# # Start-up weight loads and the final layer-norm pipeline: split decay and injection weight load, early sigmoid table, alternating normalisation buffers, and last lot shared between two engines

A Trainium2 kernel in raw Bass, reviewed for correctness before it was run.

## The reference

~~~python
import numpy as np
import jax
import jax.numpy as jnp
def _softmax(x, axis=-1):
    return jax.nn.softmax(x, axis=axis)
def _gelu(x):
    return jax.nn.gelu(x, approximate=True)
def _silu(x):
    return jax.nn.silu(x)
def _sigmoid(x):
    return jax.nn.sigmoid(x)
def _layernorm(x, axis=-1, eps=1e-05):
    m = jnp.mean(x, axis=axis, keepdims=True)
    v = jnp.var(x, axis=axis, keepdims=True)
    return (x - m) / jnp.sqrt(v + eps)
def _scatter_add(tgt, idx, src, axis=0):
    return tgt.at[idx].add(src)
def _segment_sum(src, seg, n):
    return jax.ops.segment_sum(src, seg, n)
kernel_name = 'mk_seq_postln_d1_jaxref_r4_0c1eed'
def setup_inputs(seed: int=0):
    np.random.seed(seed)
    _w = jnp.asarray
    def _L0_attn_setup():
        import jax, jax.numpy as jnp
        import numpy as np
        B, T, D = (8, 1024, 256)
        LN_EPS = 1e-05
        def _diagonal_ssm_layer(x, Wd, bd, Wi, bi, gamma, beta):
            decays = jax.nn.sigmoid(jnp.einsum('btd,de->bte', x, Wd) + bd)
            inj = jnp.einsum('btd,de->bte', x, Wi) + bi
            def step(h, di):
                d, i = di
                h = d * h + i
                return (h, h)
            h0 = jnp.zeros((x.shape[0], x.shape[2]), dtype=x.dtype)
            _, states = jax.lax.scan(step, h0, (decays.transpose(1, 0, 2), inj.transpose(1, 0, 2)))
            states = states.transpose(1, 0, 2)
            mean = jnp.mean(states, axis=-1, keepdims=True)
            var = jnp.var(states, axis=-1, keepdims=True)
            normed = (states - mean) * jax.lax.rsqrt(var + LN_EPS) * gamma + beta
            return normed + x
        key = jax.random.key(seed)
        k0, k1, k2 = jax.random.split(key, 3)
        scale = 0.02
        x = jax.random.normal(k0, (B, T, D), dtype=jnp.float32)
        Wd = jax.random.normal(k1, (D, D), dtype=jnp.float32) * scale
        bd = jnp.full((D,), 1.4, dtype=jnp.float32)
        Wi = jax.random.normal(k2, (D, D), dtype=jnp.float32) * scale
        bi = jnp.zeros((D,), dtype=jnp.float32)
        gamma = jnp.ones((D,), dtype=jnp.float32)
        beta = jnp.zeros((D,), dtype=jnp.float32)
        return {'x': x, 'Wd': Wd, 'bd': bd, 'Wi': Wi, 'bi': bi, 'gamma': gamma, 'beta': beta}
    _L0_attn_in = _L0_attn_setup()
    def _L0_ffn_setup():
        import jax, jax.numpy as jnp
        import numpy as np
        E, K = (8, 4)
        B, S, D = (4, 256, 256)
        H = D * 2 * 4 // 3
        def _swiglu(u, w1, w2, w3):
            h = jnp.einsum('...d,hd->...h', u, w1)
            v = jnp.einsum('...d,hd->...h', u, w2)
            return jnp.einsum('...h,dh->...d', jax.nn.sigmoid(h) * h * v, w3)
        key = jax.random.key(seed)
        ks = jax.random.split(key, 9)
        std = 0.02
        return {'x': jax.random.normal(ks[0], (B, S, D), jnp.float32), 'Wg': jax.random.normal(ks[1], (E, D), jnp.float32) * std, 'routing_bias': jnp.zeros((E,), jnp.float32), 'W1': jax.random.normal(ks[2], (E, H, D), jnp.float32) * std, 'W2': jax.random.normal(ks[3], (E, H, D), jnp.float32) * std, 'W3': jax.random.normal(ks[4], (E, D, H), jnp.float32) * std, 'Ws1': jax.random.normal(ks[5], (H, D), jnp.float32) * std, 'Ws2': jax.random.normal(ks[6], (H, D), jnp.float32) * std, 'Ws3': jax.random.normal(ks[7], (D, H), jnp.float32) * std}
    _L0_ffn_in = _L0_ffn_setup()
    _d = {'L0_attn_x': _L0_attn_in['x'], 'L0_attn_Wd': _L0_attn_in['Wd'], 'L0_attn_bd': _L0_attn_in['bd'], 'L0_attn_Wi': _L0_attn_in['Wi'], 'L0_attn_bi': _L0_attn_in['bi'], 'L0_attn_gamma': _L0_attn_in['gamma'], 'L0_attn_beta': _L0_attn_in['beta'], 'L0_ffn_Wg': _L0_ffn_in['Wg'], 'L0_ffn_routing_bias': _L0_ffn_in['routing_bias'], 'L0_ffn_W1': _L0_ffn_in['W1'], 'L0_ffn_W2': _L0_ffn_in['W2'], 'L0_ffn_W3': _L0_ffn_in['W3'], 'L0_ffn_Ws1': _L0_ffn_in['Ws1'], 'L0_ffn_Ws2': _L0_ffn_in['Ws2'], 'L0_ffn_Ws3': _L0_ffn_in['Ws3']}
    _x0 = _d['L0_attn_x']
    _d['L0_attn_x'] = jax.random.normal(jax.random.fold_in(jax.random.key(seed), 1), (2, 2048, 256), dtype=_x0.dtype)
    del _x0
    return _d
def reference(L0_attn_x, L0_attn_Wd, L0_attn_bd, L0_attn_Wi, L0_attn_bi, L0_attn_gamma, L0_attn_beta, L0_ffn_Wg, L0_ffn_routing_bias, L0_ffn_W1, L0_ffn_W2, L0_ffn_W3, L0_ffn_Ws1, L0_ffn_Ws2, L0_ffn_Ws3):
    def _L0_attn_ref(x, Wd, bd, Wi, bi, gamma, beta):
        import jax, jax.numpy as jnp
        import numpy as np
        B, T, D = (8, 1024, 256)
        LN_EPS = 1e-05
        def _diagonal_ssm_layer(x, Wd, bd, Wi, bi, gamma, beta):
            decays = jax.nn.sigmoid(jnp.einsum('btd,de->bte', x, Wd) + bd)
            inj = jnp.einsum('btd,de->bte', x, Wi) + bi
            def step(h, di):
                d, i = di
                h = d * h + i
                return (h, h)
            h0 = jnp.zeros((x.shape[0], x.shape[2]), dtype=x.dtype)
            _, states = jax.lax.scan(step, h0, (decays.transpose(1, 0, 2), inj.transpose(1, 0, 2)))
            states = states.transpose(1, 0, 2)
            mean = jnp.mean(states, axis=-1, keepdims=True)
            var = jnp.var(states, axis=-1, keepdims=True)
            normed = (states - mean) * jax.lax.rsqrt(var + LN_EPS) * gamma + beta
            return normed + x
        return _diagonal_ssm_layer(x, Wd, bd, Wi, bi, gamma, beta)
    def _L0_ffn_ref(x, Wg, routing_bias, W1, W2, W3, Ws1, Ws2, Ws3):
        import jax, jax.numpy as jnp
        import numpy as np
        E, K = (8, 4)
        B, S, D = (4, 256, 256)
        H = D * 2 * 4 // 3
        def _swiglu(u, w1, w2, w3):
            h = jnp.einsum('...d,hd->...h', u, w1)
            v = jnp.einsum('...d,hd->...h', u, w2)
            return jnp.einsum('...h,dh->...d', jax.nn.sigmoid(h) * h * v, w3)
        gate = jnp.einsum('bsd,ed->bse', x, Wg) + routing_bias
        _, top_idx = jax.lax.top_k(gate, K)
        mask = jax.nn.one_hot(top_idx, E, dtype=gate.dtype).sum(-2)
        masked_gate = jnp.where(mask > 0, gate, -jnp.inf)
        probs = jax.nn.softmax(masked_gate, axis=-1)
        weights = probs * mask
        out = _swiglu(x, Ws1, Ws2, Ws3)
        h1 = jnp.einsum('bsd,ehd->ebsh', x, W1)
        h2 = jnp.einsum('bsd,ehd->ebsh', x, W2)
        eo = jnp.einsum('ebsh,edh->ebsd', jax.nn.sigmoid(h1) * h1 * h2, W3)
        out = out + jnp.einsum('ebsd,bse->bsd', eo, weights)
        return out
    x = L0_attn_x
    x = _layernorm(x + _L0_attn_ref(x, L0_attn_Wd, L0_attn_bd, L0_attn_Wi, L0_attn_bi, L0_attn_gamma, L0_attn_beta), axis=-1)
    x = _layernorm(x + _L0_ffn_ref(x, L0_ffn_Wg, L0_ffn_routing_bias, L0_ffn_W1, L0_ffn_W2, L0_ffn_W3, L0_ffn_Ws1, L0_ffn_Ws2, L0_ffn_Ws3), axis=-1)
    return x
_drawn_inputs = setup_inputs
def setup_inputs(seed=0):
    import zlib
    import numpy as np
    out = dict(_drawn_inputs(seed))
    spreads = {'L0_attn_bd': (1.399999976158142, 0.2),
     'L0_attn_bi': (0.0, 0.1),
     'L0_attn_gamma': (1.0, 0.2),
     'L0_attn_beta': (0.0, 0.1),
     'L0_ffn_routing_bias': (0.0, 0.8)}
    factors = {'L0_ffn_Wg': 5.618,
     'L0_ffn_W1': 4.065,
     'L0_ffn_W2': 3.999,
     'L0_ffn_W3': 4.004,
     'L0_ffn_Ws1': 3.615,
     'L0_ffn_Ws2': 3.563,
     'L0_ffn_Ws3': 3.561}
    for name, (base, spread) in spreads.items():
        noise = np.random.default_rng([zlib.crc32(name.encode()), seed]).standard_normal(out[name].shape)
        drawn = base * np.exp(spread * noise) if base else spread * noise
        out[name] = jnp.asarray(drawn.astype(out[name].dtype))
    for name, factor in factors.items():
        out[name] = (out[name] * factor).astype(out[name].dtype)
    return out
~~~

## The kernel before

This version passed the check below.

Parts that the change does not touch are left out, as marked.

~~~python
from contextlib import ExitStack
import numpy as np
import concourse.bass as bass
from concourse import mybir
P = 128
ALU = mybir.AluOpType
ACT = mybir.ActivationFunctionType
F32 = mybir.dt.float32
F16 = mybir.dt.float16
U32 = mybir.dt.uint32
AX_X = mybir.AxisListType.X
I32 = mybir.dt.int32
LN_EPS = 1e-5
TT = 512
JT = TT // P
TB = 256
JB = TB // P
XS = 16.0
WS = 64.0
def dims(H, D):
    full = H // P
    rem = H - full * P
    return full, rem, D // P
class Tally:
    def __init__(self, eng, sem, per_turn=0, turn=0):
        self.eng, self.sem, self.base, self.n = eng, sem, turn * per_turn, 0
    def add(self, ins):
        self.n += 1
        return ins.then_inc(self.sem, 1)
    def wait(self):
        self.eng.wait_ge(self.sem, self.base + self.n)
def build(nc, xT, x_tok, small, wpack, out):
    E1 = wpack.shape[0]
    E = E1 - 1
    K = 4
    N, D = x_tok.shape
    B = 2
    H = 682
    FC, REM, KD = dims(H, D)
    NC = FC + 1
    NT = N // P
    NSTEP = N // TT
    AHEAD = 2
    EARLY = NSTEP - AHEAD
    NS = N // TB
    S1 = 9
    S2 = NS - S1
    NR = K * N // TB + E
    MW = KD * (2 * FC + 1) * P
    DW = NC * D
    HVS = 4
    SLOTS = 3
    GS = 2
    FIELD_BITS = 7
    FIELD = 1 << FIELD_BITS
    R2 = 64
    BIG = 32768.0
    GW = E + K
    CHOSEN = 3.0e38
    PAST = -3.0e38
    EARLY_TILES = NT - JT
    EARLY_CHOSEN = 8
    OG, OB, OR, OC, OGW = 0, D, 2 * D, 2 * D + E, 2 * D + E + 4
    OW = OGW + KD * E
    SM = OW + 2 * KD * D
    NG = K * N // P + E
    assert small.shape[1] == SM and KD == 2 and B == 2 and JB == 2 and NG * P < BIG
    assert HVS == 4 and NC == 6
    assert NT < FIELD and NR < FIELD and (NG + 1) * FIELD ** 2 < 1 << 24
    OWN = [[], [0, 1], [2], [3], [4], [], [5, 6]]
    EXTRA = [0, 2, 2, 3, 2, 0, 0]
    assert OWN[-1]
    assert len(EXTRA) == S2 and sum(EXTRA) == S1 and sorted(sum(OWN, [])) == list(range(S2))
    RW = D + E
    xs = nc.dram_tensor("rows_by_place", [NG * P, RW], F32, kind="Internal").ap()
    xs_values = xs[:, 0:D].bitcast(F16)
    ctx = ExitStack()
    with ctx:
        def sb(name, shape, dt):
            return ctx.enter_context(nc.sbuf_tensor(name, shape, dt))
        def sem(name):
            return ctx.enter_context(nc.semaphore(name))
        sm = sb("sm", [P, SM], F32)
        ident = sb("ident", [P, P], F32)
        tri = sb("tri", [P, P], F16)
# ... lines 86 to 92 left out
        y_weights = y_rows[:, :, D:RW]
        work = sb("work", [P, 13, KD * TT], F32)
        def kt(n):
            return work[:, n, :].rearrange("p (k t) -> p k t", k=KD)
        def jd(n):
            return work[:, n, :].rearrange("p (j d) -> p j d", j=JT)
# ... lines 99 to 101 left out
        SETW = (MW + DW) // (KD * TT) + 1
# ... lines 103 to 105 left out
        half_beta = sb("half_beta", [P, D], F32)
        stat = sb("stat", [P, 8, 6], F32)
        mv1 = [sb(f"mv1{b}", [P, JT, 2], F32) for b in range(B)]
        mv2 = [sb(f"mv2{b}", [P, JT, 2], F32) for b in range(B)]
# ... lines 110 to 141 left out
        wa, w3 = zip(*[weight_set(f) for f in
                       [work[:, w * SETW:(w + 1) * SETW, :].rearrange("p n f -> p (n f)").bitcast(F16)
                        for w in range(2)] + [wshared]])
        SH = 2
        xb = ([sb(f"xb{n}", [P, 2 * KD, TB], F16) for n in range(2)]
              + [sb(f"xb_odd{n}", [P, 2 * KD, TB], F16) for n in range(2)]
              + [sb(f"xb_half{n}", [P, 2 * KD, P], F16) for n in range(2)])
        sil = sb("sil", [P, SLOTS, TB], F32)
        g32 = sb("g32", [P, SLOTS, TB], F32)
        g_hi = sb("g_hi", [P, NC, TB], F16)
        g_lo = sb("g_lo", [P, FC, TB], F16)
        eb = sb("eb", [P, JB, D], F32)
        row_weights = ([sb(f"row_weights{n}", [P, JB, E], F32) for n in range(2)]
                       + [sb(f"row_weights_odd{n}", [P, JB, E], F32) for n in range(2)]
                       + [sb(f"row_weights_half{n}", [P, 1, E], F32) for n in range(2)])
        nmv = sb("nmv", [P, 8, 2], F32)
        nv = sb("nv", [P, 8], F32)
        nr = sb("nr", [P, 8], F32)
        na = sb("na", [P, 8], F32)
        nb = sb("nb", [P, 8], F32)
        psA = ctx.enter_context(nc.psum_tensor("psA", [P, 4, 512], F32))
        psB = ctx.enter_context(nc.psum_tensor("psB", [P, 2, 512], F32))
        psC = ctx.enter_context(nc.psum_tensor("psC", [P, 2, 512], F32))
        small_loaded = sem("small_loaded")
        wdi_loaded = sem("wdi_loaded")
        passed = sem("passed")
        xT_loaded = [sem(f"xT_loaded{b}") for b in range(B)]
        x_loaded = [sem(f"x_loaded{b}") for b in range(B)]
        weights_loaded = sem("weights_loaded")
        bases_written = sem("bases_written")
        consts_ready = sem("consts_ready")
        pool_steps = sem("pool_steps")
        convert_steps = sem("convert_steps")
        products_ready = sem("products_ready")
        products_read = sem("products_read")
        table_loaded = sem("table_loaded")
        dve_steps = sem("dve_steps")
        u_filled = [sem(f"u_filled{b}") for b in range(B)]
        half_beta_ready = sem("half_beta_ready")
        shared_high_ready = sem("shared_high_ready")
# ... lines 182 to 221 left out
        down_read = sem("down_read")
        rows_stored = sem("rows_stored")
        rows_gathered = [sem(f"rows_gathered{q}") for q in range(GS)]
        lot_ready = sem("lot_ready")
        norm_steps = sem("norm_steps")
        groups_normed = sem("groups_normed")
        out_stored = sem("out_stored")
        block = ctx.enter_context(nc.Block())
        gamma = sm[:, OG:OG + D]
        beta = sm[:, OB:OB + D]
        rb = sm[:, OR:OR + E]
        bd = sm[:, OC:OC + 2]
        bi = sm[:, OC + 2:OC + 4]
        wg = sm[:, OGW:OGW + KD * E]
        wdi = sm[:, OW:OW + 2 * KD * D].rearrange("p (w k e) -> p w k e", w=2, k=KD)
        NCONST = 14
        steps = range(NSTEP)
        MP = MW // 4
        pieces = [(a * MP, MP) for a in range(4)] + [(MW, DW // 2), (MW + DW // 2, DW // 2)]
        UP_PIECES = 4
        def parts_of(w, a, m):
            return [(wa[w][:, i, a:a + m] if a < MW else w3[w][:, i, a - MW:a - MW + m]) for i in range(2)]
        def whole(a, m):
            return m if a + m < MW + DW else m - D
        def tok(s):
            return (s % B) * (N // B) + s // B * TT
        def counted(eng, sem_, value):
            eng.wait_ge(sem_, value)
            eng.sem_inc(passed, 1)
        def one_row(ap, t):
            return ap[:, bass.ds(t, 1), :].rearrange("p a d -> p (a d)")
# ... lines 253 to 255 left out
        def expert_row(eng, e):
            word = eng.value_load(blocks[0:1, bass.ds(e, 1)], min_val=1, max_val=(NG + 1) * FIELD ** 2 - 1)
            groups = eng.snap(word & (FIELD - 1), min_val=1, max_val=NT)
            first = eng.snap((word >> FIELD_BITS) & (FIELD - 1), min_val=0, max_val=NR)
            group = eng.snap(word >> (2 * FIELD_BITS), min_val=0, max_val=NG) if eng in moves_rows else None
            return eng.snap(groups >> 1), eng.snap(groups & 1), first, group
        def pair_rows(eng, p):
            if eng in moves_rows:
# ... lines 264 to 266 left out
            n = [eng.snap((word >> FIELD_BITS) & (FIELD - 1), min_val=1, max_val=NT),
                 eng.snap(word >> (2 * FIELD_BITS), min_val=1, max_val=NT)]
            return [(eng.snap(n[0] >> 1), eng.snap(n[0] & 1), first, None),
                    (eng.snap(n[1] >> 1), eng.snap(n[1] & 1), eng.snap(first + ((n[0] + 1) >> 1)), None)]
        def early_slot(i):
            return (S1 - i) % 2
        def late_slot(i):
            return 2 if (i - S1) % 2 == 0 else 0
        def expert_blocks(eng, w, row, run):
# ... lines 276 to 278 left out
            def rows_from(n):
                return None if group is None else group + JB * n
            with eng.If(double > 0):
                with eng.Fori(0, double) as i:
                    for slot in range(2):
                        run(TB, first + (2 * i + slot), rows_from(2 * i + slot), slot)
            with eng.If(odd > 0):
                done = eng.snap(2 * double)
                run(TB, eng.snap(first + done), None if group is None else eng.snap(group + JB * done), 2 + w)
            with eng.If(half > 0):
                run(P, eng.snap(first + full), None if group is None else eng.snap(group + JB * full), 4 + w)
        def blocks_until(eng, e):
            full, half, first, _ = expert_row(eng, e)
            return eng.snap(eng.snap(first + full) + half)
        FINISH = [[S1 + q for q in OWN[i]] + list(range(sum(EXTRA[:i]), sum(EXTRA[:i + 1]))) for i in range(S2)]
        LOTS = [i for i in range(S2) if FINISH[i]]
        ORDER = []
        for i in range(S2):
            ORDER += [q for q in dict.fromkeys([S1 + i] + FINISH[i]) if q not in ORDER]
        assert sorted(ORDER) == list(range(NS))
        def experts(eng, run, first=None):
            for p in range(E // 2):
                pair = pair_rows(eng, p)
                for w in range(2):
                    if first:
                        first(2 * p + w)
                    expert_blocks(eng, w, pair[w], lambda T, b, group, slot: run(w, T, b, group, slot))
        @block.sync
        def _(sp):
            sp.dma_start(sm[:, OW:SM], small[:, OW:SM]).then_inc(wdi_loaded, 16)
            spare = K * N
            def fill_spare():
                sp.wait_ge(consts_ready, NCONST)
                sp.dma_start(xs[spare:NG * P, :].rearrange("(n p) d -> p n d", p=P),
                             zeros[:, :].unsqueeze(1).to_broadcast([P, NG - spare // P, RW])).then_inc(spare_filled, 16)
            def room_for(b):
                if not isinstance(b, int):
                    counted(sp, xb_loaded, 48 * b)
                    counted(sp, up_ready, NC * (b - 1))
                    return
                if b > 0:
                    sp.wait_ge(xb_loaded, 48 * b)
                if b > 1:
                    sp.wait_ge(up_ready, NC * (b - 1))
            def load_shared(b, i, slot):
                room_for(b)
                for j in range(JB):
                    sp.dma_start_transpose(out=xb[slot][:, :, j * P:(j + 1) * P],
                                           in_=one_row(y_values, JB * i + j)).then_inc(xb_loaded, 16)
                sp.sem_inc(xb_loaded, 16)
            def load_turned(s):
                if s >= B:
                    sp.wait_ge(products_ready, 4 * (s - B) + 4)
                sp.dma_start(xt[s % B], xT[:, :, tok(s):tok(s) + TT]).then_inc(xT_loaded[s % B], 16)
            def fill_residual(s):
                if s >= B:
                    sp.wait_ge(first_normed, s - B + 1)
                sp.dma_start(u[s % B], half_beta[:, :].unsqueeze(1).to_broadcast([P, JT, D]))\
                    .then_inc(u_filled[s % B], 16)
            def step_of(i):
                return B * (i % (NS // B) // JB) + i // (NS // B)
            load_turned(0)
            sp.dma_start(sm[:, 0:OW], small[:, 0:OW]).then_inc(small_loaded, 16)
            load_turned(1)
            load_turned(2)
            sp.wait_ge(half_beta_ready, 1)
            fill_residual(0)
            fill_residual(1)
            for s in steps:
                if B <= s + 1 < NSTEP:
                    fill_residual(s + 1)
                if s + AHEAD + 1 < NSTEP:
                    load_turned(s + AHEAD + 1)
                if s == 1:
                    fill_spare()
                if s == EARLY:
                    sp.wait_ge(y_low_ready, step_of(0) + 1)
                    load_shared(0, 0, early_slot(0))
            for i in range(1, S1):
                sp.wait_ge(y_low_ready, step_of(i) + 1)
                load_shared(i, i, early_slot(i))
            sp.wait_ge(blocks_ready, 1)
            def load_rows(T, b, group, slot):
                room_for(S1 + b)
                J = T // P
                for j in range(J):
                    r0 = nc.s_assert_within(sp.snap((group + j) * P), 0, (NG - 1) * P)
                    sp.dma_start_transpose(out=xb[slot][:, :, j * P:(j + 1) * P], in_=xs_values[bass.ds(r0, P), :])\
                        .then_inc(xb_loaded, 16)
                if J < JB:
                    sp.sem_inc(xb_loaded, 16)
                counted(sp, down_read, S1 + b)
                r0 = nc.s_assert_within(sp.snap(group * P), 0, (NG - J) * P)
                sp.dma_start(row_weights[slot][:, :, :],
                             xs[bass.ds(r0, T), D:RW].rearrange("(j p) e -> p j e", p=P)).then_inc(xb_loaded, 16)
            for e in range(E):
                if e < K:
                    for i in range(2):
                        sp.wait_ge(scattered[e][i], 16 * NT // 2)
                sp.wait_ge(pads_written[e], 16)
                expert_blocks(sp, e % 2, expert_row(sp, e), load_rows)
            r = blocks_until(sp, E - 1)
            for i in range(S1, NS):
                load_shared(r + i, i, late_slot(i))
        @block.gpsimd
        def _(pool):
# ... lines 385 to 452 left out
            for s in steps:
# ... lines 454 to 457 left out
                if s == len(pieces):
                    pool.wait_ge(shared_low_ready, len(pieces) + 1)
                    fetch(1)
            def convert_step(t, n, w, i):
# ... lines 462 to 487 left out
            def pad_rows(e):
                pool.indirect_dma_start(
                    out=xs, out_offset=bass.IndirectOffsetOnAxis(ap=pad_at[:, e:e + 1], axis=0),
                    in_=zeros[:, :], in_offset=None, bounds_check=NG * P - 1, oob_is_err=False)\
                    .then_inc(pads_written[e], 16)
            def scatter(k, overlapped=0, beside=None):
                for n in range(NT):
                    if n > 1 and (n < overlapped or overlapped and n % 2 == 0):
# ... lines 496 to 498 left out
                    pool.indirect_dma_start(
                        out=xs, out_offset=bass.IndirectOffsetOnAxis(ap=place[:, k, n:n + 1], axis=0),
                        in_=y_rows[:, n, :], in_offset=None).then_inc(scattered[k][n % 2], 16)
                    if beside:
                        beside(n)
# ... lines 504 to 515 left out
            pad_rows(0)
            pool.wait_ge(first_low_ready, len(pieces) + 1)
            fetch(2)
            pool.wait_ge(blocks_ready, 1)
# ... lines 520 to 531 left out
            def gather(k, n):
# ... lines 533 to 536 left out
                pool.indirect_dma_start(
                    out=y_sum[:, n, :], out_offset=None, in_=xs,
                    in_offset=bass.IndirectOffsetOnAxis(ap=place[:, k, n:n + 1], axis=0), compute_op=ALU.add)\
                    .then_inc(rows_gathered[q], 16)
                turn[0] += 1
            def combine(k):
                if k == 0:
                    pool.wait_ge(down_read, S1 + 1)
                order = range(NT) if k < K - 1 else [n for q in ORDER for n in range(q * JB, (q + 1) * JB)]
                for n in order:
                    gather(k, n)
            for e in range(E):
                done = blocks_until(pool, e)
                if 1 <= e < E - 2:
                    counted(pool, down_ready, done + S1)
                    convert(e + 3, e % 2)
                    if e + 4 <= E:
                        fetch(e + 4)
                if e >= E - K:
                    counted(pool, rows_stored, done * 16 + 16)
                    combine(e - (E - K))
        @block.scalar
        def _(act):
            act.wait_ge(small_loaded, 16)
            def acts(s, ms=range(KD)):
                b = s % B
                if s >= B:
                    act.wait_ge(states_ready, 2 * (s - B) + 2)
                for m in ms:
                    act.wait_ge(products_ready, 4 * s + 2 * m + 1)
                    act.activation(dec[b][:, m, :], psA[:, 2 * m, :], ACT.Sigmoid, bias=bd[:, m:m + 1])\
                        .then_inc(products_read, 1)
                    act.wait_ge(products_ready, 4 * s + 2 * m + 2)
                    act.activation(inj[b][:, m, :], psA[:, 2 * m + 1, :], ACT.Identity, bias=bi[:, m:m + 1])\
                        .then_inc(products_read, 1)
            def normed(s):
                b = s % B
                g0 = tok(s) // P
                act.wait_ge(rstd2_ready, s + 1)
                for j in range(JT):
                    last = act.activation(y[:, g0 + j, :], zr[b][:, j, :], ACT.Identity,
                                          scale=rs2[b][:, j:j + 1], bias=nb2[b][:, j:j + 1])
                last.then_inc(y_ready, 1)
                act.wait_ge(y_ready, s + 1)
                act.activation(y_hl[:, g0:g0 + JT, 0, :], y[:, g0:g0 + JT, :], ACT.Copy, scale=XS)\
                    .then_inc(y_high_ready, 1)
            def turned(s):
                act.wait_ge(yT_turned, s + 1)
                act.activation(yT, psC[:, :, :], ACT.Copy).then_inc(yT_ready, 1)
            def shared_high(i):
                a, m = pieces[i]
                if i == 0:
                    act.wait_ge(weights_loaded, 16)
                act.activation(parts_of(SH, a, m)[0], stage[:, a:a + m], ACT.Copy, scale=WS)\
                    .then_inc(shared_high_ready, 1)
            for s in range(AHEAD):
                acts(s)
            for s in steps:
# ... lines 595 to 600 left out
                if s + AHEAD < NSTEP:
                    acts(s + AHEAD, [1])
                if s < len(pieces):
                    shared_high(s)
            def last_rows():
                normed(NSTEP - 1)
                turned(NSTEP - 1)
            def ffn_block(g, T=TB, ahead=None, beside=None):
                def silu(c):
                    act.wait_ge(up_ready, NC * g + c + 1)
                    act.wait_ge(gated_ready, NC * g + c + 1 - SLOTS + HVS)
                    n = P if c < FC else REM
                    r0 = 0 if c < FC else R2
                    act.activation(sil[r0:r0 + n, c % SLOTS, 0:T], psA[0:n, c % HVS, 0:T], ACT.Silu,
                                   scale=1.0 / (XS * WS)).then_inc(silu_ready, 1)
                def high(c):
                    act.wait_ge(gated_ready, NC * g + c + 1 + HVS)
# ... lines 618 to 635 left out
            def expert_rows(e, T, b, group, slot):
# ... lines 637 to 640 left out
                J = T // P
                for j in range(J):
                    last = act.activation(eb[:, j, :], psB[:, j, 0:D], ACT.Copy,
                                          scale=row_weights[slot][:, j, e:e + 1])
                last.then_inc(down_read, 1)
                act.wait_ge(down_read, b + S1 + 2)
                r0 = nc.s_assert_within(act.snap(group * P), 0, (NG - J) * P)
                act.dma_start(xs[bass.ds(r0, T), 0:D].rearrange("(j p) d -> p j d", p=P), eb[:, 0:J, :])\
                    .then_inc(rows_stored, 16)
            def first_high(i):
                a, m = pieces[i]
                if i == 0:
                    act.wait_ge(weights_loaded, 32)
                    act.wait_ge(states_ready, 2 * NSTEP)
                act.activation(parts_of(0, a, m)[0], stage[:, a:a + m], ACT.Copy, scale=WS)\
                    .then_inc(first_high_ready, 1)
            ffn_block(0, ahead=last_rows)
            ffn_block(1)
            act.wait_ge(shifted_ready, 1)
            act.activation(ex[:, :, :], ex[:, :, :], ACT.Exp).then_inc(exps_ready, 1)
            act.activation(nmv[:, 0, 0:2], bd, ACT.Silu).then_inc(table_loaded, 1)
            act.wait_ge(table_loaded, 1)
            for g in range(2, S1):
                ffn_block(g, beside=lambda c: first_high(2 * (g - 2) + (c == 3)) if g < 5 and c in (1, 3) else None)
            act.wait_ge(blocks_ready, 1)
            for e in range(E):
                expert_blocks(act, e % 2, expert_row(act, e),
                              lambda T, b, group, slot: expert_rows(e, T, b, group, slot))
            r = blocks_until(act, E - 1)
            stored = [0]
            def norm_groups(lot, part, parts):
                if part == 0:
                    act.wait_ge(lot_ready, lot + 1)
                groups = list(enumerate(q * JB + j for q in FINISH[LOTS[lot]] for j in range(JB)))
                for a, n in groups[part * len(groups) // parts:(part + 1) * len(groups) // parts]:
                    act.activation(y[:, n, :], y[:, n, :], ACT.Identity, scale=nr[:, a:a + 1], bias=nb[:, a:a + 1])\
                        .then_inc(groups_normed, 1)
            def store(lot):
                act.wait_ge(groups_normed, JB * sum(len(FINISH[i]) for i in LOTS[:lot + 1]))
                pairs = FINISH[LOTS[lot]]
                for run in [[q for q in pairs if q >= S1], [q for q in pairs if q < S1]]:
                    if run:
                        q, m = run[0], len(run)
                        act.dma_start(out[q * TB:(q + m) * TB, :].rearrange("(j p) d -> p j d", p=P),
                                      y[:, q * JB:(q + m) * JB, :]).then_inc(out_stored, 16)
                        stored[0] += 1
            for i in range(S2):
                lot = LOTS.index(i - 2) if i - 2 in LOTS else None
                ffn_block(r + S1 + i, beside=None if lot is None else lambda c: norm_groups(lot, c, NC - 1))
                if lot is not None:
                    store(lot)
            for lot in [n for n, i in enumerate(LOTS) if i >= S2 - 2]:
                norm_groups(lot, 0, 1)
                store(lot)
            act.wait_ge(out_stored, 16 * stored[0])
        @block.tensor
        def _(pe):
            pe.wait_ge(wdi_loaded, 16)
            def products(s, ms=range(KD)):
                b = s % B
                pe.wait_ge(xT_loaded[b], 16 * (s // B) + 16)
                for m in ms:
                    for w in range(2):
                        q = 2 * m + w
                        if s:
                            pe.wait_ge(products_read, 4 * (s - 1) + q + 1)
                        for k in range(KD):
                            last = pe.matmul(psA[:, q, :], wdi[:, w, k, m * P:(m + 1) * P], xt[b][:, k, :],
                                             start=(k == 0), stop=(k == KD - 1))
                        last.then_inc(products_ready, 1)
            def states(s):
                b = s % B
                pe.wait_ge(states_ready, 2 * s + 2)
                for h in range(2):
                    if s:
                        pe.wait_ge(states_read, 2 * (s - 1) + h + 1)
                    for j in range(2):
                        for m in range(KD):
                            t0 = (2 * h + j) * P
                            last = pe.transpose(psB[:, h, j * D + m * P:j * D + (m + 1) * P],
                                                st[b][:, m, t0:t0 + P], ident[:, :])
                    last.then_inc(states_turned, 1)
            def y_turned(s):
                g0 = tok(s) // P
                pe.wait_ge(y_ready, s + 1)
                if s:
                    pe.wait_ge(logits_ready, s)
                for k in range(KD):
                    for j in range(JT):
                        last = pe.transpose(psC[:, k, j * P:(j + 1) * P], y[:, g0 + j, k * P:(k + 1) * P], ident[:, :])
                last.then_inc(yT_turned, 1)
            def gates(s):
                pe.wait_ge(yT_ready, s + 1)
                for j in range(JT):
                    for k in range(KD):
                        last = pe.matmul(psC[:, 0, j * E:(j + 1) * E], yT[:, k, j * P:(j + 1) * P],
                                         wg[:, k * E:(k + 1) * E], start=(k == 0), stop=(k == KD - 1))
                last.then_inc(logits_summed, 1)
            def ranks():
# ... lines 740 to 743 left out
            def up(w, g, chunks, T=TB, slot=0):
                W = wa[w][:, :, :].rearrange("p s (k c n) -> p s k c n", k=KD, n=P)
                def side(dst, ci):
                    for k in range(KD):
                        for n, (ws, xs_) in enumerate([(0, 0), (0, 1), (1, 0)]):
                            last = pe.matmul(dst, W[:, ws, k, ci, :], xb[slot][:, KD * xs_ + k, 0:T],
                                             start=(k == 0 and n == 0), stop=(k == KD - 1 and n == 2))
                    return last
                pe.wait_ge(xb_loaded, 48 * g + 48)
# ... lines 753 to 759 left out
            def down(w, g, T=TB):
# ... lines 761 to 775 left out
                last.then_inc(down_ready, 1)
            def ffn_block(w, g, T=TB, slot=0, between=None):
                up(w, g, range(NC), T, slot)
                if between:
# ... lines 780 to 808 left out
            pe.wait_ge(states_read, 2 * NSTEP)
            pe.wait_ge(shared_low_ready, len(pieces) + 1)
            down(SH, 0)
            pe.wait_ge(logits_ready, NSTEP)
# ... lines 813 to 816 left out
            experts(pe, lambda w, T, b, group, slot: ffn_block(w, b + S1, T, slot),
                    first=lambda e: pe.wait_ge(weight_set_ready, e) if e else pe.wait_ge(first_low_ready, len(pieces) + 1))
            r = blocks_until(pe, E - 1)
            for i in range(S1, NS):
                ffn_block(SH, r + i, slot=late_slot(i))
        @block.vector
        def _(dve):
# ... lines 824 to 836 left out
            def first_norm(s):
# ... lines 838 to 844 left out
                for j in range(JT):
                    ins = dve.bn_aggr(mv1[b][:, j, :], stat[:, j, :])
                ins.then_inc(moments1_ready, 1)
                dve.wait_ge(moments1_ready, s + 1)
                if s >= B:
                    dve.wait_ge(y_ready, s - B + 1)
                for j in range(JT):
                    ins = dve.scalar_tensor_tensor(zr[b][:, j, :], psB[:, j // 2, (j % 2) * D:(j % 2 + 1) * D],
                                                   mv1[b][:, j, 0:1], gamma, ALU.subtract, ALU.mult)
                    if j % 2:
                        ins.then_inc(states_read, 1)
                if s + 1 < NSTEP:
                    scan(s + 1, 1)
# ... lines 858 to 862 left out
                for j in range(JT):
                    ins = dve.scalar_tensor_tensor(zr[b][:, j, :], zr[b][:, j, :], rs1[b][:, j:j + 1], u[b][:, j, :],
                                                   ALU.mult, ALU.add)
                ins.then_inc(first_normed, 1)
                dve.wait_ge(first_normed, s + 1)
                if s:
# ... lines 869 to 873 left out
                for j in range(JT):
                    ins = dve.bn_aggr(mv2[b][:, j, :], stat[:, JT + j, :])
                ins.then_inc(moments2_ready, 1)
            def low_rows(s):
                g0 = tok(s) // P
# ... lines 879 to 1005 left out
            def first_low(i):
# ... lines 1007 to 1014 left out
                if full < m:
                    dve.scalar_tensor_tensor(lo[0:R2, full:m], stage[0:R2, a + full:a + m], WS, hi[0:R2, full:m],
                                             ALU.mult, ALU.subtract).then_inc(first_low_ready, 1)
            def ffn_block(g, T=TB, beside=None, later=None):
                def gated(c):
                    dve.wait_ge(gated_low_ready, NC * g + c + 1)
# ... lines 1021 to 1042 left out
            def add_shared(g, i):
                dve.wait_ge(down_ready, g + 1)
                for j in range(JB):
                    n = i * JB + j
                    ins = dve.scalar_tensor_tensor(one(y, n), psB[:, j, 0:D], 1.0 / WS, one(y, n), ALU.mult, ALU.add)
                ins.then_inc(down_read, 1)
            t = Tally(dve, dve_steps)
            for s, m in ((0, 0), (0, 1), (1, 0)):
                scan(s, m)
            for s in steps:
# ... lines 1053 to 1055 left out
                if s + 2 < NSTEP:
                    scan(s + 2, 0)
                if 1 <= s <= len(pieces):
                    shared_low(s - 1)
            logits(NSTEP - 2)
# ... lines 1061 to 1078 left out
            add_shared(2, 2)
            ffn_block(3, beside=sizes, later=2)
            add_shared(3, 3)
            ffn_block(4, later=4)
            add_shared(4, 4)
            for g in range(5, S1):
                ffn_block(g)
                add_shared(g, g)
            dve.wait_ge(blocks_ready, 1)
            experts(dve, lambda w, T, b, group, slot: ffn_block(b + S1, T))
            r = blocks_until(dve, E - 1)
            t = Tally(dve, norm_steps)
            def finish(lot, pairs):
                groups = [y[:, q * JB + j, :] for q in pairs for j in range(JB)]
                m = len(groups)
                if lot:
                    dve.wait_ge(groups_normed, JB * sum(len(FINISH[i]) for i in LOTS[:lot]))
                for j in range(m):
                    ins = dve.bn_stats(stat[:, j, :], groups[j])
                t.add(ins)
                t.wait()
                for j in range(m):
                    ins = dve.bn_aggr(nmv[:, j, :], stat[:, j, :])
                t.add(ins)
                t.wait()
                v, r_, a, mean = nv[:, 0:m], nr[:, 0:m], na[:, 0:m], nmv[:, 0:m, 0]
                t.add(dve.tensor_scalar(v, nmv[:, 0:m, 1], LN_EPS, None, ALU.add))
                t.wait()
                t.add(dve.tensor_single_scalar(a.bitcast(I32), v.bitcast(I32), 1, ALU.logical_shift_right))
                t.wait()
                t.add(dve.tensor_scalar(r_.bitcast(I32), a.bitcast(I32), -1.0, float(0x5f3759df), ALU.mult, ALU.add))
                for _ in range(3):
                    t.wait()
                    t.add(dve.tensor_tensor(a, r_, r_, ALU.mult))
                    t.wait()
                    t.add(dve.scalar_tensor_tensor(a, a, -0.5, v, ALU.mult, ALU.mult))
                    t.wait()
                    t.add(dve.scalar_tensor_tensor(r_, a, 1.5, r_, ALU.add, ALU.mult))
                t.wait()
                dve.scalar_tensor_tensor(nb[:, 0:m], mean, -1.0, r_, ALU.mult, ALU.mult).then_inc(lot_ready, 1)
            def gathered(q):
                for m in range((K - 1) * NT + JB * q, (K - 1) * NT + JB * (q + 1)):
                    dve.wait_ge(rows_gathered[m % GS], 16 * (m // GS + 1))
            for i in range(S2):
                g = r + S1 + i
                ffn_block(g)
                if i - 1 in LOTS:
                    lot = FINISH[i - 1]
                    gathered(max(ORDER.index(q) for q in lot))
                    counted(dve, down_read, g + 1)
                    finish(LOTS.index(i - 1), lot)
                gathered(ORDER.index(S1 + i))
                add_shared(g, S1 + i)
            counted(dve, down_read, g + 2)
            finish(len(LOTS) - 1, FINISH[S2 - 1])
def pack(a):
    x = np.asarray(a["L0_attn_x"])
    B, T, D = x.shape
# ... lines 1137 to 1140 left out
    def rows(m):
        m = np.asarray(m)
        return m.reshape(D // P, P, -1).transpose(1, 0, 2).reshape(P, -1)
    small = np.concatenate(
        [np.broadcast_to(np.asarray(a[f"L0_attn_{n}"])[None], (P, D)) for n in ("gamma", "beta")]
        + [np.broadcast_to(np.asarray(a["L0_ffn_routing_bias"])[None], (P, a["L0_ffn_routing_bias"].shape[0]))]
        + [cols(a["L0_attn_bd"]), cols(a["L0_attn_bi"]), rows(np.asarray(a["L0_ffn_Wg"]).T)]
        + [rows(a["L0_attn_Wd"]), rows(a["L0_attn_Wi"])], axis=1)
    W1 = np.concatenate([np.asarray(a["L0_ffn_Ws1"])[None], np.asarray(a["L0_ffn_W1"])])
    W2 = np.concatenate([np.asarray(a["L0_ffn_Ws2"])[None], np.asarray(a["L0_ffn_W2"])])
    W3 = np.concatenate([np.asarray(a["L0_ffn_Ws3"])[None], np.asarray(a["L0_ffn_W3"])])
    E1, H, _ = W1.shape
    FC, REM, KD = dims(H, D)
    up = np.zeros((E1, P, KD, 2 * FC + 1, P), W1.dtype)
    for n, w in enumerate((W1, W2)):
        wt = w.transpose(0, 2, 1).reshape(E1, KD, P, H).transpose(0, 2, 1, 3)
        up[:, :, :, n:2 * FC:2, :] = wt[..., :FC * P].reshape(E1, P, KD, FC, P)
        up[:, :, :, 2 * FC, n * 64:n * 64 + REM] = wt[..., FC * P:]
    down = np.zeros((E1, P, FC + 1, D), W3.dtype)
# ... lines 1160 to 1163 left out
    wpack = np.concatenate([up.reshape(E1, P, -1), down.reshape(E1, P, -1)], axis=2)
    return {"xT": xT, "x_tok": x_tok, "small": np.ascontiguousarray(small), "wpack": np.ascontiguousarray(wpack)}
def kernel(**inputs):
    import concourse.bacc as bacc
# ... lines 1168 to 1170 left out
    args = [nc.dram_tensor(n, v.shape, mybir.dt.from_np(v.dtype), kind="ExternalInput").ap()
            for n, v in arrays.items()]
    out = nc.dram_tensor("out", arrays["x_tok"].shape, F32, kind="ExternalOutput").ap()
# ... lines 1174 to 1177 left out
~~~

## The change

The change shortens both ends of the kernel. At the start, the decay and injection weights arrive in two column halves, so the first products can begin on half of them, and a small Sigmoid on the Scalar engine brings in its activation table early. At the end, the last two row pairs become lots of their own. The statistics buffers alternate between two sets so that the Vector engine can run a lot further ahead, and the last lot's normalisation is divided between the Scalar and Vector engines.

~~~diff
--- before.py
+++ after.py
@@ -66,9 +66,9 @@
     NG = K * N // P + E
     assert small.shape[1] == SM and KD == 2 and B == 2 and JB == 2 and NG * P < BIG
     assert HVS == 4 and NC == 6
     assert NT < FIELD and NR < FIELD and (NG + 1) * FIELD ** 2 < 1 << 24
-    OWN = [[], [0, 1], [2], [3], [4], [], [5, 6]]
+    OWN = [[], [0, 1], [2], [3], [4], [5], [6]]
     EXTRA = [0, 2, 2, 3, 2, 0, 0]
     assert OWN[-1]
     assert len(EXTRA) == S2 and sum(EXTRA) == S1 and sorted(sum(OWN, [])) == list(range(S2))
     RW = D + E
@@ -153,18 +153,16 @@
         eb = sb("eb", [P, JB, D], F32)
         row_weights = ([sb(f"row_weights{n}", [P, JB, E], F32) for n in range(2)]
                        + [sb(f"row_weights_odd{n}", [P, JB, E], F32) for n in range(2)]
                        + [sb(f"row_weights_half{n}", [P, 1, E], F32) for n in range(2)])
-        nmv = sb("nmv", [P, 8, 2], F32)
-        nv = sb("nv", [P, 8], F32)
-        nr = sb("nr", [P, 8], F32)
-        na = sb("na", [P, 8], F32)
-        nb = sb("nb", [P, 8], F32)
+        nmv = [sb(f"nmv{n}", [P, 8, 2], F32) for n in range(2)]
+        nv, nr, na, nb = ([sb(f"{name}{n}", [P, 8], F32) for n in range(2)] for name in ("nv", "nr", "na", "nb"))
         psA = ctx.enter_context(nc.psum_tensor("psA", [P, 4, 512], F32))
         psB = ctx.enter_context(nc.psum_tensor("psB", [P, 2, 512], F32))
         psC = ctx.enter_context(nc.psum_tensor("psC", [P, 2, 512], F32))
         small_loaded = sem("small_loaded")
-        wdi_loaded = sem("wdi_loaded")
+        wdi_loaded = [sem(f"wdi_loaded{m}") for m in range(KD)]
+        sigmoid_loaded = sem("sigmoid_loaded")
         passed = sem("passed")
         xT_loaded = [sem(f"xT_loaded{b}") for b in range(B)]
         x_loaded = [sem(f"x_loaded{b}") for b in range(B)]
         weights_loaded = sem("weights_loaded")
@@ -233,8 +231,10 @@
         bd = sm[:, OC:OC + 2]
         bi = sm[:, OC + 2:OC + 4]
         wg = sm[:, OGW:OGW + KD * E]
         wdi = sm[:, OW:OW + 2 * KD * D].rearrange("p (w k e) -> p w k e", w=2, k=KD)
+        wdi_rows = sm[:, OW:SM].rearrange("p (n e) -> p n e", e=D)
+        small_wdi = small[:, OW:SM].rearrange("p (n e) -> p n e", e=D)
         NCONST = 14
         steps = range(NSTEP)
         MP = MW // 4
         pieces = [(a * MP, MP) for a in range(4)] + [(MW, DW // 2), (MW + DW // 2, DW // 2)]
@@ -304,9 +304,12 @@
                         first(2 * p + w)
                     expert_blocks(eng, w, pair[w], lambda T, b, group, slot: run(w, T, b, group, slot))
         @block.sync
         def _(sp):
-            sp.dma_start(sm[:, OW:SM], small[:, OW:SM]).then_inc(wdi_loaded, 16)
+            def load_wdi(m):
+                sp.dma_start(wdi_rows[:, :, m * P:(m + 1) * P], small_wdi[:, :, m * P:(m + 1) * P])\
+                    .then_inc(wdi_loaded[m], 16)
+            load_wdi(0)
             spare = K * N
             def fill_spare():
                 sp.wait_ge(consts_ready, NCONST)
                 sp.dma_start(xs[spare:NG * P, :].rearrange("(n p) d -> p n d", p=P),
@@ -337,8 +340,9 @@
                     .then_inc(u_filled[s % B], 16)
             def step_of(i):
                 return B * (i % (NS // B) // JB) + i // (NS // B)
             load_turned(0)
+            load_wdi(1)
             sp.dma_start(sm[:, 0:OW], small[:, 0:OW]).then_inc(small_loaded, 16)
             load_turned(1)
             load_turned(2)
             sp.wait_ge(half_beta_ready, 1)
@@ -556,8 +560,11 @@
                     counted(pool, rows_stored, done * 16 + 16)
                     combine(e - (E - K))
         @block.scalar
         def _(act):
+            act.wait_ge(wdi_loaded[0], 16)
+            act.activation(nmv[0][:, 0, 0:1], sm[:, OW:OW + 1], ACT.Sigmoid).then_inc(sigmoid_loaded, 1)
+            act.wait_ge(sigmoid_loaded, 1)
             act.wait_ge(small_loaded, 16)
             def acts(s, ms=range(KD)):
                 b = s % B
                 if s >= B:
@@ -657,9 +664,9 @@
             ffn_block(0, ahead=last_rows)
             ffn_block(1)
             act.wait_ge(shifted_ready, 1)
             act.activation(ex[:, :, :], ex[:, :, :], ACT.Exp).then_inc(exps_ready, 1)
-            act.activation(nmv[:, 0, 0:2], bd, ACT.Silu).then_inc(table_loaded, 1)
+            act.activation(nmv[0][:, 0, 0:2], bd, ACT.Silu).then_inc(table_loaded, 1)
             act.wait_ge(table_loaded, 1)
             for g in range(2, S1):
                 ffn_block(g, beside=lambda c: first_high(2 * (g - 2) + (c == 3)) if g < 5 and c in (1, 3) else None)
             act.wait_ge(blocks_ready, 1)
@@ -671,10 +678,13 @@
             def norm_groups(lot, part, parts):
                 if part == 0:
                     act.wait_ge(lot_ready, lot + 1)
                 groups = list(enumerate(q * JB + j for q in FINISH[LOTS[lot]] for j in range(JB)))
+                if lot == len(LOTS) - 1:
+                    groups = groups[:len(groups) // 2]
                 for a, n in groups[part * len(groups) // parts:(part + 1) * len(groups) // parts]:
-                    act.activation(y[:, n, :], y[:, n, :], ACT.Identity, scale=nr[:, a:a + 1], bias=nb[:, a:a + 1])\
+                    act.activation(y[:, n, :], y[:, n, :], ACT.Identity,
+                                   scale=nr[lot % 2][:, a:a + 1], bias=nb[lot % 2][:, a:a + 1])\
                         .then_inc(groups_normed, 1)
             def store(lot):
                 act.wait_ge(groups_normed, JB * sum(len(FINISH[i]) for i in LOTS[:lot + 1]))
                 pairs = FINISH[LOTS[lot]]
@@ -694,13 +704,14 @@
                 store(lot)
             act.wait_ge(out_stored, 16 * stored[0])
         @block.tensor
         def _(pe):
-            pe.wait_ge(wdi_loaded, 16)
             def products(s, ms=range(KD)):
                 b = s % B
                 pe.wait_ge(xT_loaded[b], 16 * (s // B) + 16)
                 for m in ms:
+                    if s == 0:
+                        pe.wait_ge(wdi_loaded[m], 16)
                     for w in range(2):
                         q = 2 * m + w
                         if s:
                             pe.wait_ge(products_read, 4 * (s - 1) + q + 1)
@@ -1090,20 +1101,21 @@
             t = Tally(dve, norm_steps)
             def finish(lot, pairs):
                 groups = [y[:, q * JB + j, :] for q in pairs for j in range(JB)]
                 m = len(groups)
-                if lot:
-                    dve.wait_ge(groups_normed, JB * sum(len(FINISH[i]) for i in LOTS[:lot]))
+                nmv_, nv_, nr_, na_, nb_ = (n[lot % 2] for n in (nmv, nv, nr, na, nb))
+                if lot > 1:
+                    dve.wait_ge(groups_normed, JB * sum(len(FINISH[i]) for i in LOTS[:lot - 1]))
                 for j in range(m):
                     ins = dve.bn_stats(stat[:, j, :], groups[j])
                 t.add(ins)
                 t.wait()
                 for j in range(m):
-                    ins = dve.bn_aggr(nmv[:, j, :], stat[:, j, :])
+                    ins = dve.bn_aggr(nmv_[:, j, :], stat[:, j, :])
                 t.add(ins)
                 t.wait()
-                v, r_, a, mean = nv[:, 0:m], nr[:, 0:m], na[:, 0:m], nmv[:, 0:m, 0]
-                t.add(dve.tensor_scalar(v, nmv[:, 0:m, 1], LN_EPS, None, ALU.add))
+                v, r_, a, mean = nv_[:, 0:m], nr_[:, 0:m], na_[:, 0:m], nmv_[:, 0:m, 0]
+                t.add(dve.tensor_scalar(v, nmv_[:, 0:m, 1], LN_EPS, None, ALU.add))
                 t.wait()
                 t.add(dve.tensor_single_scalar(a.bitcast(I32), v.bitcast(I32), 1, ALU.logical_shift_right))
                 t.wait()
                 t.add(dve.tensor_scalar(r_.bitcast(I32), a.bitcast(I32), -1.0, float(0x5f3759df), ALU.mult, ALU.add))
@@ -1114,9 +1126,14 @@
                     t.add(dve.scalar_tensor_tensor(a, a, -0.5, v, ALU.mult, ALU.mult))
                     t.wait()
                     t.add(dve.scalar_tensor_tensor(r_, a, 1.5, r_, ALU.add, ALU.mult))
                 t.wait()
-                dve.scalar_tensor_tensor(nb[:, 0:m], mean, -1.0, r_, ALU.mult, ALU.mult).then_inc(lot_ready, 1)
+                dve.scalar_tensor_tensor(nb_[:, 0:m], mean, -1.0, r_, ALU.mult, ALU.mult).then_inc(lot_ready, 1)
+                if lot == len(LOTS) - 1:
+                    dve.wait_ge(lot_ready, lot + 1)
+                    for j in range(m // 2, m):
+                        dve.tensor_scalar(groups[j], groups[j], nr_[:, j:j + 1], nb_[:, j:j + 1],
+                                          ALU.mult, ALU.add).then_inc(groups_normed, 1)
             def gathered(q):
                 for m in range((K - 1) * NT + JB * q, (K - 1) * NT + JB * (q + 1)):
                     dve.wait_ge(rows_gathered[m % GS], 16 * (m // GS + 1))
             for i in range(S2):
~~~

## The check

The check is the build for the chip, then a run in the instruction-level simulator with its race detector on. The run must end, and the outputs must be finite and agree with the reference within bounds. The ways it can end:

A. it passes
B. a data race: two accesses to the same memory (SBUF, PSUM or DRAM) that nothing orders, a PSUM bank conflict among them
C. a semaphore race: a wait that different increments can meet, or an increment or clear that is not ordered with a wait and can change what the wait sees
D. deadlock or hang: instructions wait on each other for ever, whether the build finds the cycle, the simulator stops, or the run times out
E. NaN or inf turns up in an output or on the way
F. wrong values: finite, but they differ from the reference by more than the check allows
G. a read of memory that was never written or still holds another tile's data, or an access out of bounds
H. the build refuses the kernel: no space, an operand or instruction that the hardware rules do not allow, or a check of the builder such as low-precision accumulation
I. the chip stops the program with an error

## The review, before the run

**Shapes and lots.** N = 4096, so NS = 16, S1 = 9 and S2 = 7. `FINISH` is now `[], [9,10,0,1], [11,2,3], [12,4,5,6], [13,7,8], [14], [15]`, and `LOTS` = [1..6], six lots. The largest lot has 8 groups, which fits `[P, 8]`. `ORDER` still covers all 16 pairs.

**Split weight load.** `wdi_rows[:, :, m * P:(m + 1) * P]` covers all four (w, k) rows of column half m. That is exactly what `wdi[:, w, k, m * P:(m + 1) * P]` reads. The tensor engine waits on `wdi_loaded[m]` at s = 0, and later trips follow in program order. The two loads and the `sm[:, 0:OW]` load write disjoint bytes. Safe.

**Early Sigmoid.** It reads column `OW`, which lies in half 0, after `wdi_loaded[0]` reaches 16. Its write to `nmv[0]` is ordered before the later Silu write by `sigmoid_loaded`. Safe.

**Alternating buffers.** Lot n reuses the set of lot n-2. `LOTS[:lot - 1]` covers lots 0..n-2, so the wait is the right one. The awaited values are 8, 14, 22 and 28 for lots 2 to 5. Each is produced in a Scalar block that needs nothing later from the Vector engine, so there is no cycle. `stat` is not doubled, but only the Vector engine uses it here, and `t.wait()` follows each `bn_aggr`.

**Last lot, data.** Pair 15 has groups 30 and 31. The Scalar engine takes group 30 and the Vector engine takes 31. The Vector engine waits for `lot_ready` 6 before reading `nr_` and `nb_`, which covers its own read-after-write. The rows are disjoint.

**`groups_normed`, the doubtful place.** Until now only the Scalar engine incremented it, so any threshold named one particular activation. The Vector engine now increments it too, through `.then_inc(groups_normed, 1)` at the end of `finish(5)`.

- Lots 0 to 3 contribute 2·(4+3+4+3) = 28.
- Lot 4 contributes 2, both from Scalar activations on groups 28 and 29.
- Lot 5 contributes 2, one from each engine.
- `store(4)` waits for 30 and `store(5)` waits for 32.

The wait for 32 needs every increment, so it is unambiguous. The wait for 30 is meant to be met by the two Scalar increments of lot 4. It can equally be met by 28 plus one Scalar increment plus the Vector increment of lot 5.

What could order the Vector increment after lot 4's activations? `finish(5)` waits only for `groups_normed` ≥ 28, the sum over `LOTS[:4]`, which stops short of lot 4. The other waits ahead of it include `down_read`, `down_ready`, `rows_gathered`, and its own `norm_steps` and `lot_ready`. The Scalar signals of block 6 that the Vector engine consumes come from `ffn_block`, before `norm_groups(4, 0, 1)`. None of these shows that lot 4's activations have finished.

The old wait covered all earlier lots (`LOTS[:lot]`, here 30) and would have closed this. Relaxing it for the double buffer and adding a second incrementing engine together open the hole. If the Scalar engine is late, `store(4)` may send pair 14 before group 29 is normalised.

In ordinary timing the Vector engine has a long chain of small operations before its increment, so the numbers would probably come out right. A checker that asks which increments can satisfy a wait does not depend on that timing.

`down_read` has three incrementing engines, but each block's down product waits for the previous read, so its increments are ordered.

**Remaining points.** The extra tensors cost about 192 bytes per partition, and there are two more semaphores. The numerics are unchanged apart from which engine applies the scale and bias. `stored` counts the additional store correctly.

The place that deserves the least trust is the wait for 30 in `store(4)`.

A 9%, B 6%, C 79%, D 2%, E 0.5%, F 1%, G 0.5%, H 1.5%, I 0.5%

Forecast: C

## The result

The version failed with a semaphore race.

~~~text
SemaphoreRace: DVE (I-18982) increments semaphore 182:groups_normed from 30 to 31 and is not ordered after Activation (I-8186)'s wait for it >= 30, which can be met by Activation (I-8183) (incremented it to 29), Activation (I-8184) (incremented it to 30) and also by Activation (I-8183) (incremented it to 29) and this update: on hardware the wait may pass after either.
~~~

## The repair

A later version passed the same check. Against the failing version:

~~~diff
--- before.py
+++ after.py
@@ -217,18 +217,19 @@
         gated_high_ready = sem("gated_high_ready")
         gated_low_ready = sem("gated_low_ready")
         down_ready = sem("down_ready")
         down_read = sem("down_read")
         rows_stored = sem("rows_stored")
         rows_gathered = [sem(f"rows_gathered{q}") for q in range(GS)]
         lot_ready = sem("lot_ready")
         norm_steps = sem("norm_steps")
         groups_normed = sem("groups_normed")
+        last_normed = sem("last_normed")
         out_stored = sem("out_stored")
         block = ctx.enter_context(nc.Block())
         gamma = sm[:, OG:OG + D]
         beta = sm[:, OB:OB + D]
         rb = sm[:, OR:OR + E]
         bd = sm[:, OC:OC + 2]
         bi = sm[:, OC + 2:OC + 4]
         wg = sm[:, OGW:OGW + KD * E]
         wdi = sm[:, OW:OW + 2 * KD * D].rearrange("p (w k e) -> p w k e", w=2, k=KD)
@@ -680,19 +681,22 @@
                     act.wait_ge(lot_ready, lot + 1)
                 groups = list(enumerate(q * JB + j for q in FINISH[LOTS[lot]] for j in range(JB)))
                 if lot == len(LOTS) - 1:
                     groups = groups[:len(groups) // 2]
                 for a, n in groups[part * len(groups) // parts:(part + 1) * len(groups) // parts]:
                     act.activation(y[:, n, :], y[:, n, :], ACT.Identity,
                                    scale=nr[lot % 2][:, a:a + 1], bias=nb[lot % 2][:, a:a + 1])\
                         .then_inc(groups_normed, 1)
             def store(lot):
-                act.wait_ge(groups_normed, JB * sum(len(FINISH[i]) for i in LOTS[:lot + 1]))
+                by_dve = JB * len(FINISH[LOTS[lot]]) // 2 if lot == len(LOTS) - 1 else 0
+                act.wait_ge(groups_normed, JB * sum(len(FINISH[i]) for i in LOTS[:lot + 1]) - by_dve)
+                if by_dve:
+                    act.wait_ge(last_normed, by_dve)
                 pairs = FINISH[LOTS[lot]]
                 for run in [[q for q in pairs if q >= S1], [q for q in pairs if q < S1]]:
                     if run:
                         q, m = run[0], len(run)
                         act.dma_start(out[q * TB:(q + m) * TB, :].rearrange("(j p) d -> p j d", p=P),
                                       y[:, q * JB:(q + m) * JB, :]).then_inc(out_stored, 16)
                         stored[0] += 1
             for i in range(S2):
                 lot = LOTS.index(i - 2) if i - 2 in LOTS else None
@@ -1126,19 +1130,19 @@
                     t.add(dve.scalar_tensor_tensor(a, a, -0.5, v, ALU.mult, ALU.mult))
                     t.wait()
                     t.add(dve.scalar_tensor_tensor(r_, a, 1.5, r_, ALU.add, ALU.mult))
                 t.wait()
                 dve.scalar_tensor_tensor(nb_[:, 0:m], mean, -1.0, r_, ALU.mult, ALU.mult).then_inc(lot_ready, 1)
                 if lot == len(LOTS) - 1:
                     dve.wait_ge(lot_ready, lot + 1)
                     for j in range(m // 2, m):
                         dve.tensor_scalar(groups[j], groups[j], nr_[:, j:j + 1], nb_[:, j:j + 1],
-                                          ALU.mult, ALU.add).then_inc(groups_normed, 1)
+                                          ALU.mult, ALU.add).then_inc(last_normed, 1)
             def gathered(q):
                 for m in range((K - 1) * NT + JB * q, (K - 1) * NT + JB * (q + 1)):
                     dve.wait_ge(rows_gathered[m % GS], 16 * (m // GS + 1))
             for i in range(S2):
                 g = r + S1 + i
                 ffn_block(g)
                 if i - 1 in LOTS:
                     lot = FINISH[i - 1]
                     gathered(max(ORDER.index(q) for q in lot))
~~~

## Which parts matter

Each of these was run through the same check:

- only the part of the repair at lines 226 to 226 (from `out_stored = sem("out_stored")`) of the failing version: failed with a semaphore race, as before
- the repair without its part at lines 689 to 689 (from `act.wait_ge(groups_normed, JB * sum(len(FINISH[i]) for i in LOTS[:lot `) of the failing version: deadlocked ("DeadlockException: Deadlock detected! / simulate(): machine quiescent with 5 timeline(s) still parked — deadlock: /   core 0 I-18991: parked on SemWait { wait: SyncWait { sync_type: semaphore, id: 97, ant_name: Some("barrier_Pool_Activation_PE_DVE_SP_release"), wait_mode: sem_ge_imm, wait_value: Some(1), wait_reg: None }, receive_overhead_ns: 12 }")
- the repair without its part at lines 1135 to 1135 (from `ALU.mult, ALU.add).then_inc(groups_normed, 1)`) of the failing version: failed with a semaphore race, as before

## Why

**The fault.** After the change two engines increment `groups_normed`. The Scalar engine does so in `norm_groups`, and the Vector engine now does so at the end of the last `finish` with `ALU.mult, ALU.add).then_inc(groups_normed, 1)`. A wait on a shared counter sees a total and cannot tell whose increments made it.

**The numbers.** With `OWN` and `EXTRA` as changed, the six lots hold 4, 3, 4, 3, 1 and 1 pairs, each of two groups. The running totals are 8, 14, 22, 28, 30 and 32.

- Lots 0 to 3 bring the counter to 28.
- The two Scalar activations of lot 4 bring it to 29 and 30. They are the message's I-8183 and I-8184.
- `store(4)` waits for 30 through `JB * sum(len(FINISH[i]) for i in LOTS[:lot + 1])`. That is the wait of I-8186.
- Before its own increment, `finish(5)` waits on `groups_normed` only for the sum over `LOTS[:lot - 1]`, which is 28. Nothing shown makes it wait for lot 4's activations.

In the simulated run the Vector increment came after both of lot 4's, from 30 to 31. Nothing enforces that order. The sum 28, plus the increment for group 28, plus the Vector increment, also makes 30. `store(4)` could then send pair 14 while group 29 is still being normalised. These are the two ways of meeting the wait that the tool lists.

**What made it possible.** Before the change only the Scalar engine incremented this semaphore, so the 30th count always named one activation. The second incrementing engine came in with the split of the last lot. The wait in `finish` was relaxed in the same change to let the two buffer sets overlap, and so `finish(5)` does not wait for the 30 that the old expression would give.

**The repair.** The Vector engine increments a new semaphore, `last_normed`. `groups_normed` again has one incrementing engine, so the wait for 30 can only be met by lot 4's second activation. The last store now needs 31 on `groups_normed` (32 minus `by_dve`, which is 1) and 1 on `last_normed`. This cures the fault, because the store is truly ordered behind the data it reads.

The runs of parts agree.

- Declaring `last_normed` alone leaves the race.
- Leaving out the change at line 1135 leaves the race. Within this repair, moving the increment is therefore needed to remove it.
- Leaving out the change at line 689 deadlocks. In code order the Scalar engine issues its one activation of lot 5 and then reaches the wait for 32 in `store(5)`. Only 31 increments of `groups_normed` remain, so nothing can release it. The message itself names a parked end barrier, so the Scalar wait is inferred from the count.

The declaration is needed only so that the name exists.

The split weight load, the early Sigmoid, the doubled buffers and the shorter lots stay in the later version that passed. The repair did not need to undo them.

**Not settled.** Restoring the wait over `LOTS[:lot]` for the last lot would also put the Vector increment after count 30. Whether the checker accepts that is not run. How often the bad order would occur in practice is not shown.

## On a chip

It could do harm: the Trainium skill's PSUM page says that the sequencer waits only for dispatch of earlier instructions and that increments attached to engine instructions fire on completion, so a 30th count from the Vector engine could let the Scalar queue issue the store while group 29's activation is still writing. The output could then hold un-normalised or partly normalised rows. By the code, the Vector engine must first run a long chain of small operations for lot 5, so the window looks narrow; no chip run is shown.

## The review in hindsight

The review was right. The step that decided it was to list the engines that increment `groups_normed`, and then to ask whether 28 plus one Scalar increment plus the Vector increment also reaches 30. The tool's message gives that same alternative. It then checked that `finish(5)` waits on `groups_normed` only for `LOTS[:4]`, and that the other waits ahead of the increment do not order it after lot 4's activations. It also separated the wait for 32, which needs every increment, from the wait for 30.

One claim was not put to a run. "The old wait covered all earlier lots (`LOTS[:lot]`, here 30) and would have closed this" holds as far as the counts go, but no run shows that the checker would accept it. The repair separated the semaphores instead.

"If the Scalar engine is late" can be made more exact. The store is issued by the Scalar queue itself, so the danger is an activation that has been dispatched but has not completed.

## What to carry to other kernels

When work that one engine did is split between two, look at the semaphore that counted it. Each threshold below the final total must be reachable by only one set of increments, so work out whether a later increment from the new engine could stand in for an earlier one. The remedy here was one semaphore per incrementing engine, with the waiting counts changed to match; the increment moved without its wait gave a deadlock. When a wait is relaxed for double buffering, check what else that wait was ordering.
